# A change to a kernel

A Trainium2 kernel in Tile. Each change is traced through the code before it is run; then its result is given, and at the end why.

## The inputs

From the reference program:

~~~python
kernel_name = 'mk_conv_preact_d2_conv_nhwc768_6fa7ff'
def setup_inputs(seed: int = 0):
    np.random.seed(seed)
    _w = jnp.asarray
    def _rec_inputs():
        import jax
        import jax.numpy as jnp
        _gk = jax.random.key(seed)
        x = -0.0005963 + 1.001 * jax.random.normal(jax.random.fold_in(_gk, 1), (4, 32, 32, 768), jnp.float32)
        return x
    x = _rec_inputs()
    def _L0_conv_setup():
        import jax, jax.numpy as jnp
        import numpy as np
        NUM_HEADS = 12
        def _get_rel_pos(size: int, rel_pos: jnp.ndarray) -> jnp.ndarray:
            coords = jnp.arange(size)[:, None] - jnp.arange(size)[None, :] + (size - 1)
            return rel_pos[coords]
        key = jax.random.key(seed)
        ks = jax.random.split(key, 6)
        C = 768
        hd = C // NUM_HEADS
        H = W = 32
        x = jax.random.normal(ks[0], (4, H, W, C), dtype=jnp.float32)
        Wqkv = jax.random.normal(ks[1], (C, 3 * C), dtype=jnp.float32) * 0.02
        Wproj = jax.random.normal(ks[2], (C, C), dtype=jnp.float32) * 0.02
        bproj = jax.random.normal(ks[3], (C,), dtype=jnp.float32) * 0.02
        rel_pos_h = jax.random.normal(ks[4], (2 * H - 1, hd), dtype=jnp.float32) * 0.02
        rel_pos_w = jax.random.normal(ks[5], (2 * W - 1, hd), dtype=jnp.float32) * 0.02
        return {'x': x, 'Wqkv': Wqkv, 'Wproj': Wproj, 'bproj': bproj, 'rel_pos_h': rel_pos_h, 'rel_pos_w': rel_pos_w}
    _L0_conv_all = _L0_conv_setup()
    _L0_conv_in = {k: v for k, v in _L0_conv_all.items() if k in ('Wqkv', 'Wproj', 'bproj', 'rel_pos_h', 'rel_pos_w', )}
    del _L0_conv_all
    def _L1_conv_setup():
        import jax, jax.numpy as jnp
        import numpy as np
        NUM_HEADS = 12
        def _rel_index(size):
            return jnp.arange(size)[:, None] - jnp.arange(size)[None, :] + (size - 1)
        key = jax.random.key(seed)
        ks = jax.random.split(key, 7)
        B, H, W, C = (192, 14, 14, 768)
        d = C // NUM_HEADS
        L = 2 * 14 - 1
        return {'x': jax.random.normal(ks[0], (B, H, W, C), dtype=jnp.float32), 'qkv_w': jax.random.normal(ks[1], (3 * C, C), dtype=jnp.float32) * 0.02, 'qkv_b': jax.random.normal(ks[2], (3 * C,), dtype=jnp.float32) * 0.02, 'proj_w': jax.random.normal(ks[3], (C, C), dtype=jnp.float32) * 0.02, 'proj_b': jax.random.normal(ks[4], (C,), dtype=jnp.float32) * 0.02, 'rel_pos_h': jax.random.normal(ks[5], (L, d), dtype=jnp.float32) * 0.02, 'rel_pos_w': jax.random.normal(ks[6], (L, d), dtype=jnp.float32) * 0.02}
    _L1_conv_all = _L1_conv_setup()
    _L1_conv_in = {k: v for k, v in _L1_conv_all.items() if k in ('qkv_w', 'qkv_b', 'proj_w', 'proj_b', 'rel_pos_h', 'rel_pos_w', )}
    del _L1_conv_all
    return {
        "x": x,
        "L0_conv_Wqkv": _L0_conv_in["Wqkv"],
        "L0_conv_Wproj": _L0_conv_in["Wproj"],
        "L0_conv_bproj": _L0_conv_in["bproj"],
        "L0_conv_rel_pos_h": _L0_conv_in["rel_pos_h"],
        "L0_conv_rel_pos_w": _L0_conv_in["rel_pos_w"],
        "L1_conv_qkv_w": _L1_conv_in["qkv_w"],
        "L1_conv_qkv_b": _L1_conv_in["qkv_b"],
        "L1_conv_proj_w": _L1_conv_in["proj_w"],
        "L1_conv_proj_b": _L1_conv_in["proj_b"],
        "L1_conv_rel_pos_h": _L1_conv_in["rel_pos_h"],
        "L1_conv_rel_pos_w": _L1_conv_in["rel_pos_w"],
    }
~~~

## The kernel

This version passes the check below.

~~~python
from contextlib import ExitStack
import concourse.bass as bass
import concourse.tile as tile
from concourse import mybir
from concourse._compat import with_exitstack
from concourse.masks import make_identity
FP = mybir.dt.float32
AF = mybir.ActivationFunctionType
ALU = mybir.AluOpType
ENGINES = {getattr(mybir.EngineType, e) for e in ("PE", "DVE", "Activation", "Pool", "SP")}
P = 128
B, HW, C = 4, 32, 768
S = HW * HW
NH, D = 12, 64
NC = C // P
NT = S // P
NG, GS = 32, C // 32
EPS = 1e-5
SCALE = D ** -0.5
HALF = 512
LAYERS = 2
NP = NH // 2
FULL = 2 * HW - 1
BIG = 3.0e38
AHEAD = 3
@with_exitstack
def attention_blocks(ctx: ExitStack, tc: tile.TileContext, a: dict, out: bass.AP):
    nc = tc.nc
    PSUM = bass.MemoryType.PSUM
    const = ctx.enter_context(tc.tile_pool(name="const", bufs=1))
    wpool = ctx.enter_context(tc.tile_pool(name="weights", bufs=3))
    wopool = ctx.enter_context(tc.tile_pool(name="wo", bufs=3))
    xpool = ctx.enter_context(tc.tile_pool(name="x", bufs=NC + AHEAD))
    apool = ctx.enter_context(tc.tile_pool(name="attn", bufs=6))
    qkpool = ctx.enter_context(tc.tile_pool(name="qk", bufs=2))
    vpool = ctx.enter_context(tc.tile_pool(name="v", bufs=2))
    scpool = ctx.enter_context(tc.tile_pool(name="sc", bufs=6))
    tmppool = ctx.enter_context(tc.tile_pool(name="tmp", bufs=2))
    tbpool = ctx.enter_context(tc.tile_pool(name="tb", bufs=3))
    ptpool = ctx.enter_context(tc.tile_pool(name="pt", bufs=2))
    relpool = ctx.enter_context(tc.tile_pool(name="rel", bufs=2))
    xspool = ctx.enter_context(tc.tile_pool(name="xs", bufs=1))
    iopool = ctx.enter_context(tc.tile_pool(name="io", bufs=4))
    small = ctx.enter_context(tc.tile_pool(name="small", bufs=4))
    dram = ctx.enter_context(tc.tile_pool(name="scratch", bufs=1, space=bass.MemoryType.DRAM))
    dram2 = ctx.enter_context(tc.tile_pool(name="scratch2", bufs=2, space=bass.MemoryType.DRAM))
    ps_s = ctx.enter_context(tc.tile_pool(name="ps_s", bufs=2, space=PSUM))
    ps_m = ctx.enter_context(tc.tile_pool(name="ps_m", bufs=2, space=PSUM))
    mid = [dram.tile([C, S], FP, tag=f"mid{b}", name=f"mid{b}") for b in range(B)]
    srcs = [[a["x"][b] for b in range(B)], mid]
    dsts = [mid, [out[b] for b in range(B)]]
    images = [(l, b) for l in range(LAYERS) for b in range(B)]
    NI = len(images)
    NPAIR = NI * NP
    xn_of, w_of, wo_of = {im: [] for im in range(NI)}, {}, {}
    def load_x(im, c):
        l, b = images[im]
        x = xpool.tile([P, S], FP, tag="xn", name=f"xn_{im}_{c}")
        xn_of[im].append(x)
        nc.sync.dma_start(out=x, in_=srcs[l][b][c * P : (c + 1) * P, :])
    def load_w(g, which):
        im, pair = divmod(g, NP)
        src = a[f"wqkv{images[im][0]}"][pair].rearrange("k p (c o) -> k p c o", c=NC)
        w = wpool.tile([P, NC, P], FP, tag="w", name=f"w_{g}_{which}")
        w_of[g, which] = w
        nc.sync.dma_start(out=w, in_=src[which])
    for c in range(NC):
        load_x(0, c)
    for which in range(3):
        load_w(0, which)
    ident = const.tile([P, P], FP, tag="ident", name="ident")
    make_identity(nc, ident)
    tabs = []
    for l in range(LAYERS):
        tab = const.tile([P, 2, 2 * HW], FP, tag=f"tab{l}", name=f"tab{l}")
        nc.gpsimd.memset(tab, 0.0)
        for i, ax in enumerate("hw"):
            src = a[f"rel{ax}{l}"]
            n = src.shape[1]
            nc.sync.dma_start(out=tab[:, i, FULL - n : FULL], in_=src)
            if n < FULL:
                nc.gpsimd.tensor_copy(
                    tab[:, i, : FULL - n],
                    tab[:, i, FULL - n : FULL - n + 1].to_broadcast([P, FULL - n]),
                )
        nc.gpsimd.tensor_scalar(tab, tab, 1.0 / SCALE, None, ALU.mult)
        tabs.append(tab.rearrange("p a r -> p (a r)"))
    bo = []
    for l in range(LAYERS):
        t = const.tile([P, NC], FP, tag=f"bo{l}", name=f"bo{l}")
        nc.sync.dma_start(out=t, in_=a[f"bo{l}"])
        bo.append(t)
    bqkv = const.tile([P, 3, NP], FP, tag="bqkv", name="bqkv")
    nc.sync.dma_start(out=bqkv, in_=a["bqkv1"].rearrange("p (k n) -> p k n", k=3))
    mv_of = {
        im: const.tile([P, NC, 2], FP, tag=f"mv{im}", name=f"mv_{im}") for im in range(NI)
    }
    half_stats = {}
    def stats(im, c, i, x):
        if i == 0:
            half_stats[im] = small.tile([P, 2, 6], FP, tag="st", name=f"st_{im}_{c}")
        st = half_stats[im]
        nc.vector.bn_stats(st[:, i, :], x)
        if i == 1:
            nc.vector.bn_aggr(mv_of[im][:, c, :], st.rearrange("p i s -> p (i s)"))
    def load_stats(im, c, i):
        l, b = images[im]
        if c < AHEAD:
            x = xn_of[im][c][:, i * HALF : (i + 1) * HALF]
            later.append(lambda: stats(im, c, i, x))
            return
        x = xspool.tile([P, HALF], FP, tag="xs", name=f"xs_{im}_{c}_{i}")
        nc.sync.dma_start(out=x, in_=srcs[l][b][c * P : (c + 1) * P, i * HALF : (i + 1) * HALF])
        later.append(lambda: stats(im, c, i, x))
    def norm(im):
        per = dram2.tile([C, 2], FP, tag="per", name=f"per_{im}")
        back = dram2.tile([C, 2], FP, tag="back", name=f"back_{im}")
        g = small.tile([NG, 2, GS, 2], FP, tag="g", bufs=1, name=f"g_{im}")
        st = small.tile([NG, 2, 6], FP, tag="gst", bufs=1, name=f"gst_{im}")
        mv = small.tile([NG, 3, 2], FP, tag="gmv", bufs=1, name=f"gmv_{im}")
        nrm = small.tile([P, NC, 2], FP, tag="nrm", bufs=2, name=f"nrm_{im}")
        def gather():
            nc.sync.dma_start(out=per.rearrange("(c p) s -> p c s", p=P), in_=mv_of[im])
        def by_group():
            nc.sync.dma_start(out=g[:, 0, :, :], in_=per.rearrange("(g k) s -> g k s", k=GS))
        def groups():
            for k in range(2):
                nc.vector.bn_stats(st[:, k, :], g[:, 0, :, k])
                nc.vector.bn_aggr(mv[:, k, :], st[:, k, :])
            nc.vector.tensor_scalar(mv[:, 2, 0:1], mv[:, 0, 1:2], mv[:, 1, 0:1], EPS, ALU.add, ALU.add)
            nc.scalar.activation(mv[:, 2, 1:2], mv[:, 2, 0:1], AF.Sqrt)
            nc.vector.reciprocal(mv[:, 2, 0:1], mv[:, 2, 1:2])
            for k, x in enumerate((mv[:, 0, 0:1], mv[:, 2, 0:1])):
                nc.vector.tensor_copy(g[:, 1, :, k], x.to_broadcast([NG, GS]))
            nc.sync.dma_start(out=back.rearrange("(g k) s -> g k s", k=GS), in_=g[:, 1, :, :])
        def spread():
            nc.sync.dma_start(out=nrm, in_=back.rearrange("(c p) s -> p c s", p=P))
        def apply(c):
            nc.vector.tensor_scalar(
                xn_of[im][c], xn_of[im][c], nrm[:, c, 0:1], nrm[:, c, 1:2], ALU.subtract, ALU.mult
            )
        return [gather, by_group, groups, spread], apply
    qkv_of, v_of, rel_of, t_of = {}, {}, {}, {}
    def project_in(g, which, i):
        im, pair = divmod(g, NP)
        l = images[im][0]
        xn, w = xn_of[im], w_of[g, which]
        cols = slice(i * HALF, (i + 1) * HALF)
        if i == 0:
            pool, tag = (tmppool, "tmp") if which == 2 else (qkpool, "qk"[which])
            qkv_of[g, which] = pool.tile([P, S], FP, tag=tag, name=f"{'qkv'[which]}_{g}")
        to = qkv_of[g, which][:, cols]
        if which == 2:
            to = qkv_of[g, 2].rearrange("p (k j y) -> p y k j", y=4, k=NT)[:, 2 * i : 2 * i + 2]
        t = ps_m.tile([P, 2, HALF], FP, tag="m", name=f"pj_{g}_{which}_{i}")
        for c in range(NC):
            for a in range(2):
                rows = slice(a * D, (a + 1) * D)
                nc.tensor.matmul(
                    t[:, a, :], lhsT=w[rows, c, :], rhs=xn[c][rows, cols],
                    start=(c == 0), stop=(c == NC - 1),
                )
            if c < NC - 1:
                yield True
        t = [t[:, a, :] for a in range(2)]
        if which == 2:
            t = [x.rearrange("p (y k j) -> p y k j", y=2, k=NT) for x in t]
        if l == 0:
            nc.scalar.copy(to, t[0])
        else:
            nc.scalar.activation(to, t[0], AF.Identity, bias=bqkv[:, which, pair : pair + 1])
        nc.vector.tensor_tensor(to, t[1], to, ALU.add)
        if which == 0:
            (later if g else mid).append(lambda: positions(g, i))
        if which == 2 and i == 1:
            late.append(lambda: turn_values(g))
        if i == 1 and g + 1 < NPAIR:
            later.append(lambda: load_w(g + 1, which))
        if which == 2 and i == 1 and pair == NP - 1 and im + 1 < NI:
            for c in range(AHEAD, NC):
                load_x(im + 1, c)
        yield True
    def turn_values(g):
        v_of[g] = vpool.tile([P, NT, P], FP, tag="v", name=f"v_{g}")
        t = ps_m.tile([P, NT, P], FP, tag="m", name=f"vt_{g}")
        for k in range(NT):
            nc.tensor.transpose(t[:, k, :], qkv_of[g, 2][:, k * P : (k + 1) * P], ident)
        nc.scalar.copy(v_of[g], t)
    def positions(g, i):
        l = images[g // NP][0]
        q = qkv_of[g, 0]
        if i == 0:
            t_of[g] = dram2.tile([S, 2 * P], FP, tag="tdr", name=f"tdr_{g}")
            rel_of[g] = relpool.tile([P, 2, 2, NT, HW], FP, tag="rel", name=f"rel_{g}")
        ps = ps_m.tile([P, 2, 4, P], FP, tag="m", name=f"tp_{g}_{i}")
        for j in range(4):
            for h in range(2):
                rows = slice(h * D, (h + 1) * D)
                at = 4 * i + j
                nc.tensor.matmul(
                    ps[:, h, j, :], lhsT=q[rows, at * P : (at + 1) * P], rhs=tabs[l][rows, :],
                    start=True, stop=True,
                )
        t = tmppool.tile([P, 4, 2, P], FP, tag="tmp", name=f"t_{g}_{i}")
        nc.scalar.copy(t, ps.rearrange("p h j r -> p j h r"))
        td = t_of[g]
        nc.scalar.dma_start(
            out=td[i * HALF : (i + 1) * HALF, :].rearrange("(j p) r -> p j r", p=P),
            in_=t.rearrange("p j h r -> p j (h r)"),
        )
        if i == 1:
            later.append(lambda: diagonals(g))
    def diagonals(g):
        td = t_of[g]
        for h in range(2):
            for ax in range(2):
                for y in range(4):
                    at = HW * y * 2 * P + h * P + HW - 1 + 2 * HW * ax - (y if ax == 0 else 0)
                    src = bass.AP(
                        td.tensor, td.offset + at,
                        [[2 * P - ax, HW], [P * 2 * P - (4 if ax == 0 else 0), NT], [1, HW]],
                    )
                    nc.sync.dma_start(out=rel_of[g][32 * y : 32 * y + 32, h, ax, :, :], in_=src)
    sc_of, st_of, tb_of, pt_of, attn_of = {}, {}, {}, {}, {}
    def biases(g, n):
        rel = rel_of[g]
        for h in range(2):
            sc = scpool.tile([P, HW, HW], FP, tag="sc", name=f"sc_{g}_{n}_{h}")
            sc_of[g, n, h] = sc
            nc.gpsimd.tensor_tensor(
                sc, rel[:, h, 0, n, :].unsqueeze(2).to_broadcast([P, HW, HW]),
                rel[:, h, 1, n, :].unsqueeze(1).to_broadcast([P, HW, HW]), ALU.add,
            )
    def scores(g, n):
        q, k = qkv_of[g, 0], qkv_of[g, 1]
        ps = [ps_s.tile([P, S], FP, tag="s", name=f"s_{g}_{n}_{h}") for h in range(2)]
        for i in range(2):
            cols = slice(i * HALF, (i + 1) * HALF)
            for h in range(2):
                rows = slice(h * D, (h + 1) * D)
                nc.tensor.matmul(
                    ps[h][:, cols], lhsT=q[rows, n * P : (n + 1) * P], rhs=k[rows, cols],
                    start=True, stop=True,
                )
        scale = SCALE if g // NP < B else SCALE * SCALE
        st = small.tile([P, 3, 2], FP, tag="sm", name=f"sm_{g}_{n}")
        st_of[g, n] = st
        for h in range(2):
            sc = sc_of[g, n, h].rearrange("p y x -> p (y x)")
            nc.vector.tensor_tensor_reduce(
                out=sc, in0=ps[h], in1=sc, scale=-scale, scalar=BIG, op0=ALU.add, op1=ALU.min,
                accum_out=st[:, 0, h : h + 1],
            )
            nc.scalar.activation(
                sc, sc, AF.Exp, bias=st[:, 0, h : h + 1], scale=-1.0,
                accum_out=st[:, 1, h : h + 1],
            )
    def divide(g, n):
        st = st_of[g, n]
        nc.vector.reciprocal(st[:, 2, :], st[:, 1, :])
        for h in range(2):
            sc = sc_of[g, n, h].rearrange("p y x -> p (y x)")
            nc.gpsimd.tensor_scalar(sc, sc, st[:, 2, h : h + 1], 1.0, ALU.mult, ALU.mult)
    def turn(g, n):
        quarter, j = divmod(n, 2)
        for h in range(2):
            if j == 0:
                tb_of[h] = tbpool.tile([P, HW, 2, HW], FP, tag="tb", name=f"tb_{g}_{n}_{h}")
            tb = tb_of[h]
            nc.vector.transpose(tb[:, :, j, :], sc_of[g, n, h])
            if j == 1:
                td = dram2.tile([P, S * 2], FP, tag=f"td{h}", name=f"td_{g}_{n}_{h}")
                nc.sync.dma_start(out=td, in_=tb.rearrange("p k n i -> p (k n i)"))
                behind.append(lambda queue=None, h=h, td=td: read_back(g, quarter, h, td, queue))
    def read_back(g, quarter, h, td, queue=None):
        pt = ptpool.tile([P, 4, NT, 2 * HW], FP, tag=f"pt{h}", name=f"pt_{g}_{quarter}_{h}")
        pt_of[g, quarter, h] = pt
        (queue or nc.sync).dma_start(
            out=pt.rearrange("p r k t -> p r (k t)"),
            in_=td.rearrange("(r j) (y t) -> (j y) r t", r=4, y=4),
        )
    def weigh(g, quarter):
        if quarter == 0:
            attn_of[g] = apool.tile([P, S], FP, tag="attn", name=f"attn_{g}")
        av = ps_m.tile([P, S], FP, tag="m", name=f"av_{g}_{quarter}")[:, : 2 * P]
        for k in range(NT):
            for h in range(2):
                rows = slice(h * D, (h + 1) * D)
                nc.tensor.matmul(
                    av[rows, :], lhsT=v_of[g][:, k, rows], rhs=pt_of[g, quarter, h][:, :, k, :],
                    start=(k == 0), stop=(k == NT - 1),
                )
        at = quarter * 2 * P
        nc.vector.tensor_copy(
            attn_of[g][:, at : at + 2 * P].rearrange("p (n r i) -> p r n i", n=2, r=4),
            av.rearrange("p (r n i) -> p r n i", n=2, r=4),
        )
    def cuts(im):
        return [0, NC // 2, NC] if im + 1 < NI else [0, NC // 2, NC - 1, NC]
    parts = [(im, p, o, i) for im in range(NI) for p in range(2) for o in range(NC) for i in range(2)]
    place = {part: at for at, part in enumerate(parts)}
    part_of, res_of, sum_of = {}, {}, {}
    fetched = [0, 0]
    def fetch(upto):
        while fetched[0] <= min(upto + 2, len(parts) - 1):
            im, p, o, i = parts[fetched[0]]
            c0, c1 = cuts(im)[p : p + 2]
            if i == 0:
                w = wopool.tile([P, NC // 2, P], FP, tag="wo", name=f"wo_{im}_{p}_{o}")
                nc.sync.dma_start(
                    out=w[:, : c1 - c0, :],
                    in_=a[f"wo{images[im][0]}"][o][:, c0 * P : c1 * P].rearrange(
                        "p (c o) -> p c o", o=P
                    ),
                )
                for c in range(c0, c1):
                    wo_of[im, o, c] = w[:, c - c0, :]
            fetched[0] += 1
        while fetched[1] <= min(upto, len(parts) - 1):
            im, p, o, i = parts[fetched[1]]
            l, b = images[im]
            if (p, o, i) == (0, 0, 0):
                part_of[im] = dram2.tile([C, S], FP, tag="part", name=f"part_{im}")
            res = iopool.tile([P, HALF], FP, tag="res", name=f"res_{im}_{p}_{o}_{i}")
            res_of[im, p, o, i] = res
            src = srcs[l][b] if p == 0 else part_of[im]
            nc.sync.dma_start(out=res, in_=src[o * P : (o + 1) * P, i * HALF : (i + 1) * HALF])
            fetched[1] += 1
    def fetch_last():
        im = NI - 1
        w = wpool.tile([P, NC, P], FP, tag="w", name="w_last")
        src = a[f"wo{images[im][0]}"].rearrange("o p (c k) -> c p o k", c=NC)
        nc.sync.dma_start(out=w, in_=src[NC - 1])
        for o in range(NC):
            wo_of[im, o, NC - 1] = w[:, o, :]
            sum_of[o] = xpool.tile([P, S], FP, tag="xn", name=f"sum_{o}")
    def project_out(im, p, o, i):
        l, b = images[im]
        rows = slice(o * P, (o + 1) * P)
        cols = slice(i * HALF, (i + 1) * HALF)
        c0, c1 = cuts(im)[p : p + 2]
        t = ps_m.tile([P, S], FP, tag="m", name=f"o_{im}_{p}_{o}_{i}")[:, :HALF]
        for c in range(c0, c1):
            nc.tensor.matmul(
                t, lhsT=wo_of[im, o, c], rhs=attn_of[im * NP + c][:, cols],
                start=(c == c0), stop=(c == c1 - 1),
            )
            if c < c1 - 1:
                yield True
        at_end = im + 1 == NI and p > 0
        res = sum_of[o][:, cols] if at_end else res_of[im, p, o, i]
        if p == 0:
            nc.vector.scalar_tensor_tensor(res, t, bo[l][:, o : o + 1], res, ALU.add, ALU.add)
        else:
            add = res_of[im, p, o, i] if p == 1 else res
            nc.vector.tensor_tensor(res, t, add, ALU.add)
        if p == 1 and l + 1 < LAYERS:
            stats(im + B, o, i, res)
        dst = part_of[im] if p == 0 else dsts[l][b]
        if at_end:
            if p == 2:
                nc.sync.dma_start(out=dst[rows, cols], in_=res)
        else:
            early.append(lambda: nc.sync.dma_start(out=dst[rows, cols], in_=res))
        if i == 1 and p < 2:
            early.append(lambda: fetch(place[im, p, o, i] + 4))
        yield True
    early, mid, later, late, behind = [], [], [], [], []
    def run(todo):
        while todo:
            todo.pop(0)()
    def prepare(g):
        return [(project_in(g, which, i), NC) for which in range(3) for i in range(2)]
    def put_out(im, p, groups):
        c0, c1 = cuts(im)[p : p + 2]
        return [(project_out(im, p, at // 2, at % 2), c1 - c0) for at in groups]
    def at_outputs(groups):
        return groups[0][1] if groups and groups[0][1] <= NC // 2 else 0
    def take(groups, n):
        while groups and n > 0:
            group, count = groups[0]
            if next(group, None) is None:
                groups.pop(0)
            else:
                groups[0] = (group, count - 1)
                n -= 1
        while groups and groups[0][1] == 0:
            for _ in groups.pop(0)[0]:
                pass
    with tc.manual_schedule(engines=ENGINES):
        for c in range(NC):
            for i in range(2):
                stats(0, c, i, xn_of[0][c][:, i * HALF : (i + 1) * HALF])
        stages, apply = norm(0)
        for stage in stages:
            stage()
        for c in range(NC):
            apply(c)
        todo = prepare(0)
        take(todo, 2 * NC)
        mid.pop(0)()
        take(todo, NC)
        mid.pop(0)()
        later.pop()()
        take(todo, 2 * NC)
        run(later)
        fetch(3)
        biases(0, 0)
        scores(0, 0)
        divide(0, 0)
        biases(0, 1)
        units = [(g, n) for g in range(NPAIR) for n in range(NT)]
        for at, (g, n) in enumerate(units):
            im, pair = divmod(g, NP)
            end = im + 1 == NI
            if n == 0:
                shares = [NC] * NT
                ins = (todo if at == 0 else []) + (prepare(g + 1) if g + 1 < NPAIR else [])
                if pair < 3:
                    if im == 0:
                        shares = [NC] * 6 + [0, NC] if pair == 0 else [NC] * 4 + [0, NC, 0, NC]
                    todo = ins + (put_out(im - 1, 1, range(4 * pair, 4 * pair + 4)) if im else [])
                elif pair < NP - 1:
                    todo = ins + put_out(im, 0, range(4 * pair - 12, 4 * pair - 8))
                    if pair == 3 and not end:
                        stages, apply = norm(im + 1)
                else:
                    todo = ins + put_out(im, 0, range(8, 12))
                    if end:
                        fetch_last()
                        todo += put_out(im, 1, range(12)) + put_out(im, 2, range(0, 12, 2))
                        shares = [6, 3, 3, 4, 2, 4, 2, 6]
            if pair < 3 and not end and n % 4 == 0 and 2 * pair + n // 4 < AHEAD:
                load_x(im + 1, 2 * pair + n // 4)
            if pair < 3 and im + 1 < B and n % 2 == 0:
                c, i = divmod(4 * pair + n // 2, 2)
                load_stats(im + 1, (c + AHEAD) % NC, i)
            run(early)
            early, later = later, early
            if at + 2 < len(units):
                biases(*units[at + 2])
            if at + 1 < len(units):
                scores(*units[at + 1])
            ready = late[:1]
            del late[:1]
            ready_reads = list(behind)
            behind.clear()
            if pair == 3 and n % 2 and not end:
                stages[n // 2]()
            if pair == 4 and n in range(2, 2 + AHEAD) and not end:
                apply(n - 2)
            if pair == NP - 1 and n == 0 and not end:
                for c in range(AHEAD, NC):
                    apply(c)
            share = shares[n]
            first = min(share, at_outputs(todo)) if n % 2 == 0 else 0
            take(todo, first)
            turn(g, n)
            run(ready_reads)
            if at + 1 < len(units):
                divide(*units[at + 1])
            take(todo, share - first)
            if n % 2 == 0 and at > 3:
                weigh(units[at - 4][0], units[at - 4][1] // 2)
            run(ready)
        for read in behind:
            read(nc.scalar)
        weigh(NPAIR - 1, 2)
        while todo:
            take(todo, 1)
            run(early)
        weigh(NPAIR - 1, 3)
        todo = put_out(NI - 1, 2, range(1, 12, 2))
        take(todo, len(todo))
def kernel(
    x, L0_conv_Wqkv, L0_conv_Wproj, L0_conv_bproj, L0_conv_rel_pos_h, L0_conv_rel_pos_w,
    L1_conv_qkv_w, L1_conv_qkv_b, L1_conv_proj_w, L1_conv_proj_b, L1_conv_rel_pos_h,
    L1_conv_rel_pos_w,
):
    import concourse.bacc as bacc
    import numpy as np
    from concourse.bass_utils import run_bass_kernel_spmd
    def by_pair(w):
        return w.reshape(NC, P, 3, NP, P).transpose(3, 2, 1, 0, 4).reshape(NP, 3, P, NC * P)
    def by_output(w):
        return w.reshape(NC, P, NC, P).transpose(2, 1, 0, 3).reshape(NC, P, NC * P)
    def table(r):
        r = np.asarray(r)[::-1].T
        return np.concatenate([r, r], axis=0)
    arrays = {
        "x": np.asarray(x).reshape(B, S, C).transpose(0, 2, 1),
        "wqkv0": by_pair(np.asarray(L0_conv_Wqkv)),
        "wqkv1": by_pair(np.asarray(L1_conv_qkv_w).T),
        "wo0": by_output(np.asarray(L0_conv_Wproj)),
        "wo1": by_output(np.asarray(L1_conv_proj_w).T),
        "bqkv1": np.asarray(L1_conv_qkv_b).reshape(3 * NP, P).T,
        "bo0": np.asarray(L0_conv_bproj).reshape(NC, P).T,
        "bo1": np.asarray(L1_conv_proj_b).reshape(NC, P).T,
        "relh0": table(L0_conv_rel_pos_h),
        "relw0": table(L0_conv_rel_pos_w),
        "relh1": table(L1_conv_rel_pos_h),
        "relw1": table(L1_conv_rel_pos_w),
    }
    arrays = {n: np.ascontiguousarray(v) for n, v in arrays.items()}
    nc = bacc.Bacc("TRN2", target_bir_lowering=False, num_devices=1)
    aps = {n: nc.dram_tensor(f"in_{n}", v.shape, FP, kind="ExternalInput").ap() for n, v in arrays.items()}
    out = nc.dram_tensor("out", (B, C, S), FP, kind="ExternalOutput").ap()
    with tile.TileContext(nc) as tc:
        attention_blocks(tc, aps, out)
    r = run_bass_kernel_spmd(nc, [{f"in_{n}": v for n, v in arrays.items()}], core_ids=[0])
    got = r.results[0]["out"]
    return np.ascontiguousarray(got.transpose(0, 2, 1)).reshape(B, HW, HW, C)
~~~

## The check

Each version is built for the chip and then run in the instruction-level simulator with its race detector on. The run must end, and the outputs must be finite and agree with the reference within bounds. A version can fail by a data race, a semaphore race, a deadlock, NaN or inf, wrong values, a read of memory that it has not written, or a refusal by the build. The simulator fills memory that was never written with NaN and refuses most reads of bytes that still belong to an earlier tile. Tile gives a tile its slot at its first write; tiles of one tag take their slots in the order in which the code first writes them, while other ready work may be reordered; a deadlock over slots is found when the kernel is built. The race detector takes semaphore waits and drains, with what follows from them, as order. Queue order serves between TensorE's matmuls and transposes, except in the row-tile case below; on another engine it does not order a compute instruction's write after an earlier compute instruction's read, whatever the distance. It also counts as data races, when nothing orders them, two engines on one PSUM bank and 32-partition quadrant, reads included; two matmuls from different row tiles of one tiling mode into one bank and quadrant; and two Pool instructions in which different Q7 cores both read or both write the same 16 partitions, the cores being counted from each operand's start partition. A wait on an engine's compute instruction covers its earlier compute instructions. Most reads of SBUF or PSUM bytes last written under another tensor's name are refused, padding included.

## Change 1, to the kernel above

~~~diff
--- before.py
+++ after.py
@@ -271,7 +271,9 @@
             if j == 1:
                 td = dram2.tile([P, S * 2], FP, tag=f"td{h}", name=f"td_{g}_{n}_{h}")
                 nc.sync.dma_start(out=td, in_=tb.rearrange("p k n i -> p (k n i)"))
-                behind.append(lambda queue=None, h=h, td=td: read_back(g, quarter, h, td, queue))
+                (behind if quarter % 2 else behind2).append(
+                    lambda queue=None, h=h, td=td: read_back(g, quarter, h, td, queue)
+                )
     def read_back(g, quarter, h, td, queue=None):
         pt = ptpool.tile([P, 4, NT, 2 * HW], FP, tag=f"pt{h}", name=f"pt_{g}_{quarter}_{h}")
         pt_of[g, quarter, h] = pt
@@ -279,21 +281,23 @@
             out=pt.rearrange("p r k t -> p r (k t)"),
             in_=td.rearrange("(r j) (y t) -> (j y) r t", r=4, y=4),
         )
-    def weigh(g, quarter):
-        if quarter == 0:
+    def weigh(g, quarters):
+        if quarters[0] == 0:
             attn_of[g] = apool.tile([P, S], FP, tag="attn", name=f"attn_{g}")
-        av = ps_m.tile([P, S], FP, tag="m", name=f"av_{g}_{quarter}")[:, : 2 * P]
-        for k in range(NT):
-            for h in range(2):
-                rows = slice(h * D, (h + 1) * D)
-                nc.tensor.matmul(
-                    av[rows, :], lhsT=v_of[g][:, k, rows], rhs=pt_of[g, quarter, h][:, :, k, :],
-                    start=(k == 0), stop=(k == NT - 1),
-                )
-        at = quarter * 2 * P
+        n = len(quarters)
+        av = ps_m.tile([P, S], FP, tag="m", name=f"av_{g}_{quarters[0]}")[:, : n * 2 * P]
+        for at, quarter in enumerate(quarters):
+            for k in range(NT):
+                for h in range(2):
+                    rows = slice(h * D, (h + 1) * D)
+                    nc.tensor.matmul(
+                        av[rows, at * 2 * P : (at + 1) * 2 * P], lhsT=v_of[g][:, k, rows],
+                        rhs=pt_of[g, quarter, h][:, :, k, :], start=(k == 0), stop=(k == NT - 1),
+                    )
+        at = quarters[0] * 2 * P
         nc.vector.tensor_copy(
-            attn_of[g][:, at : at + 2 * P].rearrange("p (n r i) -> p r n i", n=2, r=4),
-            av.rearrange("p (r n i) -> p r n i", n=2, r=4),
+            attn_of[g][:, at : at + n * 2 * P].rearrange("p (q n r i) -> p q r n i", q=n, n=2, r=4),
+            av.rearrange("p (q r n i) -> p q r n i", q=n, n=2, r=4),
         )
     def cuts(im):
         return [0, NC // 2, NC] if im + 1 < NI else [0, NC // 2, NC - 1, NC]
@@ -363,9 +367,9 @@
         else:
             early.append(lambda: nc.sync.dma_start(out=dst[rows, cols], in_=res))
         if i == 1 and p < 2:
-            early.append(lambda: fetch(place[im, p, o, i] + 4))
+            (early if im + 1 == NI else later).append(lambda: fetch(place[im, p, o, i] + 4))
         yield True
-    early, mid, later, late, behind = [], [], [], [], []
+    early, mid, later, late, behind, behind2 = [], [], [], [], [], []
     def run(todo):
         while todo:
             todo.pop(0)()
@@ -374,8 +378,6 @@
     def put_out(im, p, groups):
         c0, c1 = cuts(im)[p : p + 2]
         return [(project_out(im, p, at // 2, at % 2), c1 - c0) for at in groups]
-    def at_outputs(groups):
-        return groups[0][1] if groups and groups[0][1] <= NC // 2 else 0
     def take(groups, n):
         while groups and n > 0:
             group, count = groups[0]
@@ -414,11 +416,11 @@
             im, pair = divmod(g, NP)
             end = im + 1 == NI
             if n == 0:
-                shares = [NC] * NT
+                shares = [6, 6, 0, 6, 12, 6, 0, 12]
                 ins = (todo if at == 0 else []) + (prepare(g + 1) if g + 1 < NPAIR else [])
                 if pair < 3:
-                    if im == 0:
-                        shares = [NC] * 6 + [0, NC] if pair == 0 else [NC] * 4 + [0, NC, 0, NC]
+                    if at == 0:
+                        shares = [12, 6, 0, 6, 12, 6, 0, 0]
                     todo = ins + (put_out(im - 1, 1, range(4 * pair, 4 * pair + 4)) if im else [])
                 elif pair < NP - 1:
                     todo = ins + put_out(im, 0, range(4 * pair - 12, 4 * pair - 8))
@@ -429,10 +431,10 @@
                     if end:
                         fetch_last()
                         todo += put_out(im, 1, range(12)) + put_out(im, 2, range(0, 12, 2))
-                        shares = [6, 3, 3, 4, 2, 4, 2, 6]
+                        shares = [0, 6, 6, 4, 2, 2, 0, 8]
             if pair < 3 and not end and n % 4 == 0 and 2 * pair + n // 4 < AHEAD:
                 load_x(im + 1, 2 * pair + n // 4)
-            if pair < 3 and im + 1 < B and n % 2 == 0:
+            if pair < 3 and im + 1 < B and n in (1, 3, 5, 6):
                 c, i = divmod(4 * pair + n // 2, 2)
                 load_stats(im + 1, (c + AHEAD) % NC, i)
             run(early)
@@ -441,35 +443,39 @@
                 biases(*units[at + 2])
             if at + 1 < len(units):
                 scores(*units[at + 1])
-            ready = late[:1]
-            del late[:1]
-            ready_reads = list(behind)
-            behind.clear()
-            if pair == 3 and n % 2 and not end:
-                stages[n // 2]()
-            if pair == 4 and n in range(2, 2 + AHEAD) and not end:
-                apply(n - 2)
-            if pair == NP - 1 and n == 0 and not end:
-                for c in range(AHEAD, NC):
-                    apply(c)
-            share = shares[n]
-            first = min(share, at_outputs(todo)) if n % 2 == 0 else 0
-            take(todo, first)
+            if late and n == NT - 1 or at == 1:
+                late.pop(0)()
+            run(behind)
+            behind, behind2 = behind2, behind
+            if pair == 3 and n in (1, 3, 6, 7) and not end:
+                stages[(1, 3, 6, 7).index(n)]()
+            if pair == 4 and n in (2, 6) and not end:
+                apply(n // 4)
             turn(g, n)
-            run(ready_reads)
             if at + 1 < len(units):
                 divide(*units[at + 1])
-            take(todo, share - first)
-            if n % 2 == 0 and at > 3:
-                weigh(units[at - 4][0], units[at - 4][1] // 2)
-            run(ready)
-        for read in behind:
+            share = shares[n]
+            if pair == 4 and n == 7 and not end:
+                take(todo, 3)
+                share -= 3
+                for c in range(2, NC):
+                    apply(c)
+            take(todo, share)
+            if n == 6:
+                weigh(g, (0, 1))
+            elif n == 2 and g:
+                weigh(g - 1, (2, 3))
+        run(behind)
+        run(early)
+        run(later)
+        for read in behind2:
             read(nc.scalar)
-        weigh(NPAIR - 1, 2)
+        weigh(NPAIR - 1, (2,))
         while todo:
             take(todo, 1)
             run(early)
-        weigh(NPAIR - 1, 3)
+            run(later)
+        weigh(NPAIR - 1, (3,))
         todo = put_out(NI - 1, 2, range(1, 12, 2))
         take(todo, len(todo))
 def kernel(
~~~

### Trace

1. Hunks in order.
 - `turn`: read-backs of even quarters go to a new list `behind2`, odd ones to `behind` (tags `pt0`, `pt1`, `td0`, `td1`).
 - `weigh`: takes a tuple of quarters. One `m` tile now holds up to 512 fp32 columns, and one `tensor_copy` has an extra dim `q`.
 - `project_out`: `fetch` goes to `later` unless the image is last (tags `wo`, `res`).
 - `at_outputs` is removed; the `shares` lists change.
 - `load_stats` runs at n in (1, 3, 5, 6) (tag `xs`, bufs=1).
 - `late` pops at n=7 or at==1 (tags `v`, `tmp`). The norm stages move to n=1, 3, 6, 7 and `apply` into pair 4.
 - The loop's tail runs `behind`, `early`, `later`, then weighs (2,) and (3,).

2. Read-back order. `run(behind)` and `behind, behind2 = behind2, behind` come before `turn(g, n)`.
 - n=1: q0 goes into `behind2`. n=2: the swap makes it `behind`. n=3: q0 is read, then q1 is appended to `behind`. n=4: q1 is read.
 - n=5: q2 goes into `behind2`. n=7: q2 is read, q3 appended. Next pair's n=0: q3 is read.
 - `pt{h}` has two slots. `weigh(g, (0, 1))` at n=6 follows q0 and q1 and precedes q2 at n=7. `weigh(g - 1, (2, 3))` at n=2 precedes the next q0 at n=3. Two are live at most, and each first write follows the old reader in code.
 - `td{h}`: q2's write at n=5 comes after q0's read at n=3.

3. Does the wider `weigh` break accumulation? 512 fp32 columns are one 2 KiB bank. `start` at k=0 of the second quarter clears the bank's bits. The PSUM page of the Trainium skill says only bits are cleared, not data, and that two groups open at once are the problem. Here `for at, quarter` is outermost, so all 8 k of the first quarter are finished before the second starts. The two h use column halves 0–63 and 64–127, disjoint quadrants, with full-height rows, so no row tiles differ.

4. Operand of the copy. 512 = q 2 × n 2 × r 4 × i 32. Destination steps are q 256, r 32, n 128, i 1: four free dims. The source is contiguous. The SBUF page of the Trainium skill gives an operand a 4-D layout beside a separate channel count, so four free dims fit. Column `at + q*256 + n*128 + r*32 + i` is what the old code wrote.

5. Work totals. An ordinary pair from image 1 on has 36 units of `prepare` plus 4 × 3 of output = 48, and [6,6,0,6,12,6,0,12] sums to 48. At at==0, 6 remain and 36 are added: 42, the sum of [12,6,0,6,12,6,0,0]. Nothing is lost when `todo` is replaced.
 - Within a pair: q at n=0, 1; k at n=3, 4; v at n=4, 5; outputs at n=7.
 - `scores(g+1, 0)` at n=7 follows k of n=4.

6. Positions and tables. q's halves finish at n=0 and 1; `later` items appended after the swap run two units on, so `positions` runs at n=2 and 3, and `diagonals` at n=4. `biases(g+1, 0)` is issued at n=6, so `rel` is written in time. `tmp`: the two position tiles finish before v's first write at n=4; v is read at n=7 by `turn_values`.

7. `late`. v(0) finishes at at=0 and is popped at at==1. v(1) finishes at n=5 and is popped at n=7. `v` has two slots: v(g+1) at n=7 replaces v(g-1), last read at n=2 of g.

8. `attn`, six slots. First write of pair p is at n=6. Outputs of part 0 read pairs 0–2 at n=7 of pairs 3–5; pair 2's last quarters are weighed at pair 3, n=2. Part 1 reads pairs 3–5 until pair 2, n=7 of the next image, before that image's fourth tile at pair 3, n=6.

9. `fetch`. Initially res 0–3 and wo for o=0..2 exist. Pair 3, n=7 runs parts 0–3; their DMAs run at the next n=0 and `fetch(5)`, `fetch(7)` at n=1, giving 4–7 for n=7. Slots are freed first. Reads of `part` come after its writes in code.
 - Last image, pair 5: shares [0,6,6,4,2,2,0,8]. n=1 runs parts 8, 9; n=2 fetches to 13 and runs 10, 11; n=3 fetches to 15 and runs 12, 13; n=4 fetches to 17; n=6 fetches to 19; n=7 runs 16–19. The tail's `run(early)` fetches to 23. Part 12 needs pair 4 complete, weighed at n=2: met at n=3.

10. Norm. Indices 4*pair + n//2 still cover 0..11. The last stats run at pair 2, n=7; gather is at pair 3, n=1; spread at n=7 after `groups` at n=6. `load_x(im + 1, 3..5)` is issued in pair 4 at n=5, `apply(2..5)` at n=7, and pair 5, n=0 is the first use. `n // 4` gives 0 and 1 for n=2 and 6, so each chunk is applied once.

11. `xs` with one slot. Stats appended before the swap run one unit later. Pair 0: load at n=1, stats at 2; load at 3, stats at 4; load at 5, stats due in `run(early)` at n=6. But at n=6 `load_stats` is called before `run(early)`, so the new `xs` is written in code before the old one's `bn_stats`. Is that a slot deadlock?
 - The new DMA on the sync queue waits for that `bn_stats`. `early` then holds [`load_w` for k, `stats`]; `load_w` only queues on sync.
 - `bn_stats` on VectorE waits for the n=5 DMA, which is earlier on sync, and for earlier VectorE work, all of which depends on earlier code. No VectorE instruction stands between that needs a later sync DMA. No cycle exists, provided the builder orders each engine by itself; how `tc.manual_schedule` treats this is not printed.
 - Pair 1, n=5 and 6 use chunk 0 from `xn`, so only pair 0 of images 0–2 meets this.

12. Tail. q2 of the last pair is read at n=7; `run(behind)` reads q3 on sync; `behind2` is empty. `weigh((2,))` and `weigh((3,))` have q=1, whose shapes hold. The even outputs of part 2 need columns 0–511, weighed at n=6; the odd ones follow `weigh((3,))`.

13. Weighing. No wrong value or unordered access appears. The riskiest access is the `xs` DMA at n=6 ahead of its predecessor's reader. It is closed by the separate queues: `nc.sync.dma_start(out=x, ...)` waits, while `nc.vector.bn_stats(st[:, i, :], x)` needs only the earlier load. The remaining doubts are a build-time slot deadlock there and, less so, the four-dim copy. The forecast is a pass.

Verdict before the run: it passes the check (chance of passing: 75 in 100).

### Result

The version passed the check. It also gave the right result on a Trainium2 chip.

## Why change 1 passed

A near version read memory that it had not written, or went out of bounds:

~~~text
RuntimeError: Attempt to read data for sbuf tensor mv_1_156 (id: 22) accessed memory that's partially uninitialized
~~~

From that version to this one:

~~~diff
--- before.py
+++ after.py
@@ -436,5 +436,5 @@
                 load_x(im + 1, 2 * pair + n // 4)
             if pair < 3 and im + 1 < B and n in (1, 3, 5, 6):
-                c, i = divmod(4 * pair + n // 2 + (n == 6), 2)
+                c, i = divmod(4 * pair + n // 2, 2)
                 load_stats(im + 1, (c + AHEAD) % NC, i)
             run(early)
~~~

The place that could most easily have broken is the moved statistics schedule. `load_stats` used to run at n = 0, 2, 4, 6; it now runs at n in (1, 3, 5, 6). `divmod(4 * pair + n // 2, 2)` still gives offsets 0, 1, 2, 3, because `6 // 2` is already 3. Over pairs 0 to 2 the indices are 0 to 11, so each of the six chunks gets i = 0 and then i = 1.

Only `if i == 1` runs `bn_aggr` into `mv_of[im][:, c, :]`. The near version added `(n == 6)`, making the offsets 0, 1, 2, 4. Its i = 1 calls were indices 1, 5 and 9 alone, which are chunks 3, 5 and 1. Indices 3, 7 and 11 were skipped, so chunks 4, 0 and 2 of `mv_1` were never written. Its message names `mv_1_156` as partially uninitialized; the reader is likely the `gather` DMA, `in_=mv_of[im]`, which takes the whole tile. The deciding rule, that unwritten bytes may as a rule not be read, comes from the check and the message; the index count comes from the code.

In this version the last `bn_aggr` is issued at pair 2, n = 7, and `gather` at pair 3, n = 1.

The trace in hindsight. Step 10 decided the case with "indices 4*pair + n//2 still cover 0..11", the very count the near version broke, and it placed the last statistics before `gather`. It did not stress that only i = 1 writes `mv_of`.

Step 13 ranked the `xs` DMA as the riskiest access, while the near version failed at the index instead. Step 11 rested on a proviso about how `tc.manual_schedule` orders engines; the pass shows that this order builds without a slot deadlock. The copy with four free dimensions in step 4 is settled too: it was accepted, and the chip gave the right result.

To carry over. When calls move to unevenly spaced loop trips, list the index that each trip produces, and check that every half whose call triggers the final write is still visited before the whole tile is read.
